# A change to a kernel

A Trainium2 kernel in raw Bass. Each change is traced through the code before it is run; then its result is given, and at the end why.

## The inputs

From the reference program:

~~~python
kernel_name = 'mk_flamingo_gated_d1_seqx_r8_f0e491'
~~~

The reference program's inputs, by name, type and shape:

~~~text
x: float32 [4, 256, 256]
ctx_512: float32 [4, 256, 64]
g_xattn: float32 [1]
g_ffn: float32 [1]
L0_xattn_q_norm_w: float32 [256]
L0_xattn_k_norm_w: float32 [64]
L0_xattn_w_out: float32 [256, 256]
L0_ffn_wq: float32 [256, 2048]
L0_ffn_bq: float32 [2048]
L0_ffn_wk: float32 [256, 2048]
L0_ffn_bk: float32 [2048]
L0_ffn_wv: float32 [256, 2048]
L0_ffn_bv: float32 [2048]
L0_ffn_wo: float32 [2048, 256]
L0_ffn_bo: float32 [256]
L0_ffn_ln1_w: float32 [256]
L0_ffn_ln1_b: float32 [256]
L0_ffn_ln2_w: float32 [256]
L0_ffn_ln2_b: float32 [256]
L0_ffn_w_gate: float32 [256, 4]
L0_ffn_we1: float32 [4, 256, 256]
L0_ffn_be1: float32 [4, 256]
L0_ffn_we2: float32 [4, 256, 256]
L0_ffn_be2: float32 [4, 256]
~~~

## The kernel

This version passes the check below. Parts that the changes do not touch are left out, as marked.

~~~python
from contextlib import ExitStack
import numpy as np
import concourse.bass as bass
from concourse import mybir
F32 = mybir.dt.float32
F32R = mybir.dt.float32r
BF16 = mybir.dt.bfloat16
I32 = mybir.dt.int32
ALU = mybir.AluOpType
ACT = mybir.ActivationFunctionType
AX = mybir.AxisListType
P = 128
B, S, D = 4, 256, 256
NT = B * S // P
KT = D // P
XH, XG, XD = 16, 4, 16
XS = 8
XP = 12
VP, VZ = 128, 96
H, HD = 16, 128
NP = H // 2
U = 2 * B
NU = NP * U
LEAD = 6
E, I, IT = 4, 256, 2
NE = E * IT
WE_CUT = (KT * E * I + NE * D) // NP
BIG = 1e30
EPS = 1e-5
RSQRT_SEED = 1597463007.0
C_ID, C_MASK, C_XCOS, C_XSIN, C_RCOSQ, C_RSINQ, C_RCOSK, C_RSINK, C_TIE = 0, 128, 384, 416, 448, 704, 960, 1216, 1472
C_END = 1488
B_BQ, B_BK, B_L1W, B_L1B, B_L2W, B_L2B, B_BE1, B_END = 0, 16, 32, 34, 36, 38, 40, 48
R_QW, R_KW, R_BO, R_GX, R_GF, R_END = 0, 256, 320, 576, 577, 578
W_Q, W_K, W_V = 0, 1, 2
def build_kernel(nc, x, ctx_in, cst, cols, rows, bv, wqkv, wo, w_out_t, w_gate, be2, we, out):
    with ExitStack() as stack:
        def sb(name, shape, dt=F32):
            return stack.enter_context(nc.sbuf_tensor(name, shape, dt))
        def ps(name, shape=(P, 512), dt=F32):
            return stack.enter_context(nc.psum_tensor(name, list(shape), dt))
        def sem(name):
            return stack.enter_context(nc.semaphore(name))
# ... lines 44 to 55 left out
        hL = sb("hL", [P, KT, NT * P], F32R)
# ... lines 57 to 73 left out
        QT = room[:, 0:4 * NT * P].rearrange("p (c n) -> p c n", c=4)
        V = sb("V", [P, NT, 256])
        sm = sb("sm", [P, 2, 384])
        nm = sb("nm", [P, 2, 2])
        rs = sb("rs", [P, 2, 2])
        PR = sb("PR", [P, 2, 512])
        PTs = sb("PTs", [P, 2, 512])
# ... lines 81 to 89 left out
        we2L = weL[:, 2048:4096].rearrange("p (e n) -> p e n", e=NE)
        G = sb("G", [P, 2, 512])
        GH = o_parts[:, :, :].rearrange("p m (k n) -> p m k n", k=IT)
        GL = qk_parts[:, :, :].rearrange("p m (k n) -> p m k n", k=IT)
        gate = sb("gate", [P, 512])
        combT = sb("combT", [E, NT, P])
        qn = sb("qn", [P, 2, D])
        kpack = V[:, :, :].rearrange("p t n -> p (t n)").bitcast(BF16).rearrange("p (n s d) -> p n s d", s=XS, d=XD)
        qpack = sb("qpack", [P, 2, 2, 8, XS, XD], BF16)
        kT = sb("kT", [P, B, XG, 256], BF16)
        qT = qk_room[:, :, :].rearrange("p a n -> p (a n)").bitcast(BF16).rearrange("p (x t h n) -> p x t h n", x=2, t=2, h=8)
        v_slots = room[:, VZ:VZ + NT * XG * VP].rearrange("p (n d) -> p n d", d=VP)
        oT = V[:, 0:2, :]
        WC = sb("WC", [P, 2, 2, P])
        WS = sb("WS", [P, 2, 2, P])
        qf, qf2, qr = G[:, 0, 0:256], G[:, 0, 256:512], G[:, 1, 0:256]
        on = sb("on", [P, 2, D])
        onT = sb("onT", [P, KT, 2, P])
        nxm = sb("nxm", [P, 2, 4])
        rden = sb("rden", [P, 2, 2, 4])
        WKC = sb("WKC", [P, 2, 64])
        WKS = sb("WKS", [P, 2, 64])
        kf = yacc[:, 0:2, :].rearrange("p t n -> p (t n)").rearrange("p (t n) -> p t n", t=NT)
        kf2 = yacc[:, 2:4, :].rearrange("p t n -> p (t n)").rearrange("p (t n) -> p t n", t=NT)
        kr = yacc[:, 4:6, :].rearrange("p t n -> p (t n)").rearrange("p (t n) -> p t n", t=NT)
        nh = sb("nh", [P, 2, D])
        hT = sm[:, :, :].rearrange("p a n -> p (a n)")[:, 0:512].rearrange("p (k n) -> p k n", k=KT)
        bank = [ps(f"bank{n}") for n in range(8)]
        S_B = bank[0:2]
        PT_B = bank[2:4]
        O_B = bank[4:6]
        M_B = bank[6:8]
        ident = cst_sb[:, C_ID:C_ID + P]
        ident_bf = bf_sb[:, 0:P]
        mask_bf = bf_sb[:, P:2 * P]
        names = """d_x0 d_x1 d_x2 d_x3 d_ctx d_cst d_rope d_cols d_rows d_bv d_wout d_small d_wqkv d_wo d_we d_sw0 d_sw1 d_out
        bf_ready dve_seq pool_seq ssk_done wtab_ready va_ready qn_ready q_parts qpack_ready kpack_ready
        m6_pe m7_pe m6_free m7_free s_pe s_max s_exp pt_pe pt_copy_act pt_copy_dve pv_pe oT_ready o_pe o_done tanh_done
        nh_ready yacc_init hT_ready hH_ready h_ready we_half we_ready
        wqk_ready wqk_half wqk_bias wv_ready wv_half wo_ready wo_half b_recip c_gmax c_gexp c_gdiff chunk_pe chunk_f chunk_cos chunk_sw rope_done
        b_s b_max b_exp b_norm b_pt b_ptcopy b_pv b_oH b_oL b_wo b_yadd v_pe v_ready
        c_nh c_tr c_hT c_hH c_h c_logit c_comb c_combT_pe c_combT c_be c_init c_mid c_gelu c_gH c_gL c_exp_pe c_acc c_fin"""
        s = {n: sem(n) for n in names.split()}
        def wait(eng, name, value):
            eng.wait_ge(s[name], value)
        x_v = x.rearrange("b (t p) d -> p (b t) d", p=P)
        ctx_v = ctx_in.rearrange("b (t p) d -> p (b t) d", p=P)
        out_v = out.rearrange("b (t p) d -> p (b t) d", p=P)
        def piece(k):
            g, j = divmod(k, 3)
            return (g, 0, [4 * g + n for n in range(4)]) if j == 0 else (g, 1, [4 * g + 2 * (j - 1) + n for n in range(2)])
# ... lines 141 to 148 left out
        NPX = XP * B
        def copied_by_act(p):
            return p % 3 != 0
        def copier(p):
            by_act = [copied_by_act(n) for n in range(p + 1)]
            return ("pt_copy_act", sum(by_act)) if by_act[p] else ("pt_copy_dve", p + 1 - sum(by_act))
        def steps(eng, step, peeled=1):
            for j in range(U):
                step(0, j)
            with eng.Fori(1, NP - peeled) as i:
                for j in range(U):
                    step(i, j)
            for i in range(NP - peeled, NP):
                for j in range(U):
                    step(i, j)
            for j in range(4):
                step(NP, j)
        def unit(i, j, lag):
            if not isinstance(i, int):
                return True
            return 0 <= U * i + j - lag < NU
        def chunk_at(j):
            return (j + LEAD) % 4, (j + LEAD) // 4 % 2
        def v_event(i, j):
            return j % 2 == 1 and (not isinstance(i, int) or (i < NP and 2 < B * i + (j + 3) // 2 < B * NP))
        def pt_copy(eng, p):
            eng.wait_ge(s["pt_pe"], p + 1)
            if p >= 2:
                eng.wait_ge(s["pv_pe"], p - 1)
            copy = eng.tensor_copy if eng is nc.vector else eng.copy
            copy(PTs[:, p % 2, :], PT_B[p % 2][:, :]).then_inc(s[copier(p)[0]], 1)
        h2T = qk_room[:, :, :].rearrange("p a n -> p (a n)").rearrange("p (k n) -> p k n", k=KT)
        second_nh = (nh, on)
        def output_bank(m):
            return bank[5 if isinstance(m, int) and m == NU // 2 - 1 else 7]
        def out_bank(m, hf):
            return bank[(6, 2)[m % 2] + hf]
# ... lines 186 to 207 left out
            def swap(n, q):
                sp.wait_ge(s["chunk_f"], n + 1)
                sp.dma_start(qk_sw[0:64, q, :], qk_f[64:128, q, :]).then_inc(s[f"d_sw{q}"], 16)
                sp.dma_start(qk_sw[64:128, q, :], qk_f[0:64, q, :]).then_inc(s[f"d_sw{q}"], 16)
            for n in range(LEAD):
                swap(n, n % 2)
            def step(i, j):
                if unit(i, j, -LEAD):
                    swap(U * i + j + LEAD, j % 2)
# ... lines 217 to 222 left out
        def _(pool):
            seq = [0]
            def link(ins):
                seq[0] += 1
                ins.then_inc(s["pool_seq"], 1)
                pool.wait_ge(s["pool_seq"], seq[0])
# ... lines 229 to 233 left out
                def table(col, heads):
                    return cst_sb[:, col + t * XD:col + (t + 1) * XD].unsqueeze(1).to_broadcast([P, heads, XD])
# ... lines 236 to 275 left out
            def low_qk(c, p):
                r, k = divmod(c, 2)
                col = B_BQ + 16 * k + 2 * p + r
                pool.tensor_copy(qk_bias[:, c:c + 1], cols_sb[:, bass.ds(col, 1)]).then_inc(s["wqk_bias"], 1)
                pool.wait_ge(s["wqk_half"], 4 * p + c + 1)
                pool.tensor_tensor(wqkL[:, c], stg[:, k, :, r * HD:(r + 1) * HD], wqkH[:, c].bitcast(F32),
                                   ALU.subtract).then_inc(s["wqk_ready"], 1)
            def low_v(p):
                pool.wait_ge(s["wv_half"], p + 1)
                pool.tensor_tensor(wvL[:, :, :], stg[:, W_V, :, :], wvH[:, :, :].bitcast(F32), ALU.subtract).then_inc(s["wv_ready"], 1)
            def low_o(p):
                pool.wait_ge(s["wo_half"], p + 1)
                pool.tensor_tensor(woL[:, :, :], stgo[:, :, :], woH[:, :, :].bitcast(F32), ALU.subtract).then_inc(s["wo_ready"], 1)
            prep(0, 0)
            prep(0, 1)
            pool.wait_ge(s["d_ctx"], 16)
            for b in range(B):
                if b == 0:
                    pool.wait_ge(s["va_ready"], 1)
                pool.tensor_copy(v_slots[:, 2 * XG * b:2 * XG * (b + 1), 0:XD], ctx_sb[:, 2 * b:2 * b + 2, :].rearrange("p t (g d) -> p (t g) d", d=XD)).then_inc(s["va_ready"], 1)
            prep(1, 0)
            prep(1, 1)
# ... lines 298 to 303 left out
            for c in range(4):
                r, k = divmod(c, 2)
                pool.tensor_copy(wqkH[:, c], stg[:, k, :, r * HD:(r + 1) * HD]).then_inc(s["wqk_half"], 1)
                low_qk(c, 0)
            pool.tensor_copy(wvH[:, :, :], stg[:, W_V, :, :]).then_inc(s["wv_half"], 1)
# ... lines 309 to 312 left out
            def hidden_low(b):
                pool.wait_ge(s["hH_ready"], b + 1)
                cut = slice(256 * b, 256 * (b + 1))
                pool.tensor_tensor(hL[:, :, cut], hT[:, :, :], hH[:, :, cut].bitcast(F32), ALU.subtract).then_inc(s["h_ready"], 1)
                pool.wait_ge(s["nh_ready"], b + 1)
                y = yacc[:, 2 * b:2 * b + 2, :]
                pool.tensor_tensor(y, y, rows_sb[:, R_BO:R_BO + D].unsqueeze(1).to_broadcast([P, 2, D]), ALU.add).then_inc(s["yacc_init"], 1)
            def rope_sin(sw_count, q, k):
                pool.wait_ge(s[f"d_sw{q}"], sw_count)
                col = C_RSINK if k else C_RSINQ
                v = qk_sw[:, q, :].rearrange("p (b t) -> p b t", b=2)
                pool.tensor_tensor(v, v, cst_sb[:, col:col + 256].unsqueeze(1).to_broadcast([P, 2, 256]), ALU.mult).then_inc(s["chunk_sw"], 1)
            for b in range(B - 1):
                hidden_low(b)
            pool.wait_ge(s["d_rope"], 16)
            for n in range(LEAD):
                rope_sin(32 * (n // 2 + 1), n % 2, n % 2)
                if n == 1:
                    hidden_low(B - 1)
            def step(i, j):
                more = not (isinstance(i, int) and i >= NP - 1)
                if more and j < 4:
                    low_qk(j, i + 1)
                if j == 3 and not (isinstance(i, int) and (i == 0 or i >= NP)):
                    low_o(i)
                if more and j == 4:
                    low_v(i + 1)
                if j == 7 and not (isinstance(i, int) and i >= NP):
                    pool.wait_ge(s["we_half"], i + 1)
                    cut = bass.ds(WE_CUT * i, WE_CUT)
                    pool.tensor_tensor(weL[:, cut], stge[:, :], weH[:, cut].bitcast(F32), ALU.subtract).then_inc(s["we_ready"], 1)
                if unit(i, j, -LEAD):
                    rope_sin(32 * (4 * i + (j + LEAD) // 2 + 1), j % 2, j % 2)
            steps(pool, step)
            def hidden_low2(b):
                pool.wait_ge(s["c_hH"], b + 1)
                cut = slice(256 * b, 256 * (b + 1))
                pool.tensor_tensor(hL[:, :, cut], h2T[:, :, cut], hH[:, :, cut].bitcast(F32), ALU.subtract).then_inc(s["c_h"], 1)
            def middle_low(n):
                pool.wait_ge(s["c_gH"], n + 1)
                pool.tensor_tensor(GL[:, (n // 2) % 2, n % 2, :], G[:, n % 2, :], GH[:, (n // 2) % 2, n % 2, :].bitcast(F32),
                                   ALU.subtract).then_inc(s["c_gL"], 1)
            hidden_low2(0)
            hidden_low2(1)
# ... lines 357 to 361 left out
        def _(act):
# ... lines 363 to 370 left out
            def q_evac(b, X, t):
                n = m6["Q", b, X, t]
                act.wait_ge(s["m6_pe"], n + 1)
                act.activation(qT[:, X, t, :, :].rearrange("p h n -> p (h n)"), bank_bf[0][:, :], ACT.Copy).then_inc(s["m6_free"], 1)
            def o_evac(b):
                act.wait_ge(s["m6_pe"], m6["OT", b] + 1)
                act.activation(onT[:, :, :, :].rearrange("p k t n -> p (k t n)"), bank[6][:, :], ACT.Copy).then_inc(s["m6_free"], 1)
            def h_high(b):
                act.wait_ge(s["hT_ready"], b + 1)
                act.activation(hH[:, :, 256 * b:256 * (b + 1)], hT[:, :, :], ACT.Copy).then_inc(s["hH_ready"], 1)
            def oT_evac(m):
                act.wait_ge(s["pv_pe"], 3 * m + 3)
                if m >= 2:
                    act.wait_ge(s["o_pe"], m - 1)
                act.activation(oT[:, m % 2, :], bank[4][:, 0:256], ACT.Copy).then_inc(s["oT_ready"], 1)
            q_evac(0, 0, 0)
            q_evac(0, 0, 1)
# ... lines 388 to 415 left out
            o_evac(B - 1)
            def chunk_out(n, q, c, guard):
                act.wait_ge(s["chunk_pe"], n + 1)
                if guard:
                    act.wait_ge(s["rope_done"], n - 1)
                act.activation(qk_f[:, q, :], O_B[q][:, :], ACT.Identity, bias=qk_bias[:, c:c + 1]).then_inc(s["chunk_f"], 1)
            act.wait_ge(s["wqk_bias"], 4)
            for n in range(LEAD):
                if n == 3:
                    h_high(B - 1)
                chunk_out(n, n % 2, n % 4, n >= 2)
            def step(i, j):
                T = U * i + j
                q = j % 2
                more = not (isinstance(i, int) and i >= NP - 1)
                if unit(i, j, 0):
                    act.wait_ge(s["b_max"], T + 1)
                    if unit(i, j, 2):
                        act.wait_ge(s["b_pt"], T - 1)
                    for t in range(2):
                        a, e = ((0, P), (P, 3 * P))[t]
                        ins = act.activation(PR[:, q, a:e], sm[:, q, a:e], ACT.Exp, bias=nm[:, q, t:t + 1], scale=-1.0,
                                             accum_out=rs[:, q, t:t + 1])
                        ins.then_inc(s["b_exp"], 1)
                if unit(i, j, -LEAD):
                    if 2 <= j < 6:
                        act.wait_ge(s["wqk_bias"], 4 * (i + 1) + j - 2 + 1)
                    chunk_out(T + LEAD, q, chunk_at(j)[0], True)
                if unit(i, j, 1):
                    act.wait_ge(s["b_pt"], T)
                    if unit(i, j, 3):
                        act.wait_ge(s["b_pv"], T - 2)
                    act.activation(PTs[:, 1 - q, 0:384], bank[2][:, 0:384], ACT.Copy).then_inc(s["b_ptcopy"], 1)
                if unit(i, j, 2):
                    act.wait_ge(s["b_pv"], T - 1)
                    if unit(i, j, 6):
                        act.wait_ge(s["b_wo"], 4 * i + (j - 2) // 2 - 1)
                    act.activation(oH[:, ((j - 2) // 2) % 2, q, :], bank[3][:, 0:256], ACT.Copy).then_inc(s["b_oH"], 1)
                if more and j < 4:
                    if j == 0:
                        act.wait_ge(s["d_wqkv"], 16 * (i + 2))
                    r, k = divmod(j, 2)
                    act.activation(wqkH[:, j], stg[:, k, :, r * HD:(r + 1) * HD], ACT.Copy).then_inc(s["wqk_half"], 1)
                if j == 3 and not (isinstance(i, int) and (i == 0 or i >= NP)):
                    act.wait_ge(s["d_wo"], 16 * (i + 1))
                    act.wait_ge(s["b_wo"], 4 * i)
                    act.activation(woH[:, :, :], stgo[:, :, :], ACT.Copy).then_inc(s["wo_half"], 1)
                if more and j == 4:
                    act.wait_ge(s["v_pe"], 4 * i + 4)
                    act.activation(wvH[:, :, :], stg[:, W_V, :, :], ACT.Copy).then_inc(s["wv_half"], 1)
                if j == 0 and not (isinstance(i, int) and (i == 0 or i >= NP)):
                    act.wait_ge(s["we_ready"], i)
                    act.dma_start(stge[:, :], we[bass.ds(i, 1)].rearrange("a p n -> (a p) n")).then_inc(s["d_we"], 16)
                if j == 5 and not (isinstance(i, int) and (i == 0 or i >= NP - 1)):
                    act.wait_ge(s["wo_ready"], i + 1)
                    act.dma_start(stgo[:, :, :], wo[bass.ds(i + 1, 1)].rearrange("a p w n -> (a p) w n")).then_inc(s["d_wo"], 16)
                if j == 6 and not (isinstance(i, int) and i >= NP):
                    act.wait_ge(s["d_we"], 16 * (i + 1))
                    act.activation(weH[:, bass.ds(WE_CUT * i, WE_CUT)], stge[:, :], ACT.Copy).then_inc(s["we_half"], 1)
                if j == 6 and not (isinstance(i, int) and i >= NP - 2):
                    act.wait_ge(s["wqk_ready"], 4 * (i + 2))
                    act.wait_ge(s["wv_ready"], i + 2)
                    act.dma_start(stg[:, :, :, :], wqkv[bass.ds(i + 2, 1)].rearrange("a p w k n -> (a p) w k n")).then_inc(s["d_wqkv"], 16)
            steps(act, step, 2)
            def hidden_high2(b):
                act.wait_ge(s["c_hT"], b + 1)
                act.activation(hH[:, :, 256 * b:256 * (b + 1)], h2T[:, :, 256 * b:256 * (b + 1)], ACT.Copy).then_inc(s["c_hH"], 1)
            hidden_high2(0)
            hidden_high2(1)
            act.wait_ge(s["b_wo"], NU // 2)
            for n in range(2 * NE):
                if n in (2, 4):
# ... lines 488 to 504 left out
        def _(dve):
            seq = [0]
            def link(ins):
                seq[0] += 1
                ins.then_inc(s["dve_seq"], 1)
                dve.wait_ge(s["dve_seq"], seq[0])
            def rsqrt_seed(v, y, t):
                link(dve.tensor_scalar(t.bitcast(I32), v.bitcast(I32), 1, None, ALU.logical_shift_right))
                link(dve.tensor_scalar(y.bitcast(I32), t.bitcast(I32), -1.0, RSQRT_SEED, ALU.mult, ALU.add))
            def rsqrt_step(v, y, t):
                link(dve.scalar_tensor_tensor(t, y, -0.5, y, ALU.mult, ALU.mult))
                link(dve.tensor_tensor(t, t, v, ALU.mult))
                link(dve.scalar_tensor_tensor(y, t, 1.5, y, ALU.add, ALU.mult))
            def rsqrt(v, y, t):
                rsqrt_seed(v, y, t)
                for _ in range(3):
                    rsqrt_step(v, y, t)
# ... lines 522 to 524 left out
            SM = lambda a, n: small[:, a:a + n]
            q_scale = lambda n: 32 + n if n < 2 else 54 + n
            def stats(first, last):
                for t in range(first, last):
                    if t % 2 == 0:
                        dve.wait_ge(s[f"d_x{t // 2}"], 16)
                    ins = dve.bn_stats(bnst[:, t, :], x_sb[:, t, :])
                link(ins)
                for t in range(first, last):
                    ins = dve.bn_aggr(mv[:, t, :], bnst[:, t, :])
                link(ins)
# ... lines 536 to 540 left out
            def norm_q(b):
                if b:
                    dve.wait_ge(s["q_parts"], 2 * b)
                for t in range(2):
                    n = 2 * b + t
                    ins = dve.tensor_scalar(qn[:, t, :], x_sb[:, n, :], mv[:, n, 0:1], small[:, q_scale(n):q_scale(n) + 1], ALU.subtract, ALU.mult)
                ins.then_inc(s["qn_ready"], 1)
# ... lines 548 to 570 left out
            def pack(b, X):
                dve.wait_ge(s["q_parts"], 2 * b + X + 1)
                v = qpack[:, X, :, :, :, :].rearrange("p t h s d -> p (t h) s d")
                dve.tensor_copy(v[:, :, 1, :], v[:, :, 0, :])
                dve.tensor_copy(v[:, :, 2, :], v[:, :, 0, :])
                dve.tensor_copy(v[:, :, 4, :], v[:, :, 3, :])
                dve.tensor_copy(v[:, :, 5, :], v[:, :, 3, :])
                dve.tensor_copy(v[:, :, 7, :], v[:, :, 6, :]).then_inc(s["qpack_ready"], 1)
            def k_out(b):
                dve.wait_ge(s["m7_pe"], m7["K", b] + 1)
                dve.tensor_copy(kT[:, b, :, :].rearrange("p g n -> p (g n)"), bank_bf[1][:, :]).then_inc(s["m7_free"], 1)
# ... lines 582 to 591 left out
            def norm_out(m):
                b, g = divmod(m, XG)
                dve.wait_ge(s["o_pe"], m + 1)
                if g == 0 and b:
                    dve.wait_ge(s["m6_pe"], m6["OT", b - 1] + 1)
                o = bank[5][:, 0:256].rearrange("p (t h d) -> p t h d", t=2, h=4)
                r = rden[:, m % 2, :, :]
                dve.reciprocal(r.unsqueeze(3), o[:, :, :, XD:XD + 1]).then_inc(s["o_done"], 1)
                dve.wait_ge(s["o_done"], 2 * m + 1)
                ins = dve.tensor_tensor(on[:, :, 64 * g:64 * (g + 1)].rearrange("p t (h d) -> p t h d", d=XD), o[:, :, :, 0:XD],
                                        r.unsqueeze(3).to_broadcast([P, 2, 4, XD]), ALU.mult)
                ins.then_inc(s["o_done"], 1)
            def residual(b, phase):
                v, y, w = SM(112, 4), SM(116, 4), SM(120, 4)
                xb = x_sb[:, 2 * b:2 * b + 2, :]
                if phase == 0:
                    dve.wait_ge(s["m7_pe"], m7["PJ", b] + 1)
                    dve.wait_ge(s["tanh_done"], 1)
                    ins = dve.scalar_tensor_tensor(xb.rearrange("p t n -> p (t n)"), bank[7][:, :], small[:, 96:97],
                                                   xb.rearrange("p t n -> p (t n)"), ALU.mult, ALU.add)
                    ins.then_inc(s["m7_free"], 1)
                if phase == 1:
                    dve.wait_ge(s["m7_free"], m7["PJ", b] + 1)
                    for t in range(2):
                        ins = dve.bn_stats(bnst[:, t, :], x_sb[:, 2 * b + t, :])
                    link(ins)
                    for t in range(2):
                        ins = dve.bn_aggr(mv[:, 2 * b + t, :], bnst[:, t, :])
                    link(ins)
                if phase == 2:
                    dve.tensor_scalar(v[:, 0:2], mv[:, 2 * b:2 * b + 2, 1], EPS, None, ALU.add)
                    link(dve.tensor_scalar(v[:, 2:4], mv[:, 2 * b:2 * b + 2, 1], 1.0 + EPS, EPS * EPS, ALU.mult, ALU.add))
                    rsqrt_seed(v, y, w)
                if 3 <= phase <= 5:
                    rsqrt_step(v, y, w)
                if phase == 5:
                    for t in range(2):
                        n = 2 * b + t
                        ins = dve.tensor_scalar(yacc[:, n, :], x_sb[:, n, :], mv[:, n, 0:1], y[:, t:t + 1], ALU.subtract, ALU.mult)
                    if b:
                        dve.wait_ge(s["m7_pe"], m7["NT", b - 1] + 1)
                    for t in range(2):
                        n = 2 * b + t
                        ins = dve.tensor_scalar(nh[:, t, :], x_sb[:, n, :], mv[:, n, 0:1], y[:, 2 + t:3 + t], ALU.subtract, ALU.mult)
                    ins.then_inc(s["nh_ready"], 1)
            def affine(b, dst, bank_n, w, bias):
                for k in range(KT):
                    ins = dve.tensor_scalar(dst[:, k, :], bank[bank_n][:, 256 * k:256 * (k + 1)], cols_sb[:, w + k:w + k + 1],
                                            cols_sb[:, bias + k:bias + k + 1], ALU.mult, ALU.add)
                return ins
            def hidden_t(b):
                dve.wait_ge(s["m7_pe"], m7["NT", b] + 1)
                if b == 0:
                    dve.wait_ge(s["d_cols"], 16)
                else:
                    dve.wait_ge(s["h_ready"], b)
                ins = affine(b, hT, 7, B_L1W, B_L1B)
                ins.then_inc(s["m7_free"], 1)
                dve.wait_ge(s["m7_free"], m7["NT", b] + 1)
                dve.memset(small[:, 110:111], 0.0).then_inc(s["hT_ready"], 1)
# ... lines 652 to 683 left out
            def rope_cos(n, q, c, cols_):
                dve.wait_ge(s["chunk_f"], n + 1)
                col = C_RCOSK if c % 2 else C_RCOSQ
                dve.tensor_tensor(QT[:, c, cols_].rearrange("p (b t) -> p b t", b=2), qk_f[:, q, :].rearrange("p (b t) -> p b t", b=2),
                                  cst_sb[:, col:col + 256].unsqueeze(1).to_broadcast([P, 2, 256]), ALU.mult).then_inc(s["chunk_cos"], 1)
            def rope_add(n, q, c, cols_):
                dve.wait_ge(s["chunk_sw"], n + 1)
                dve.wait_ge(s["chunk_cos"], n + 1)
                dve.tensor_tensor(QT[:, c, cols_], QT[:, c, cols_], qk_sw[:, q, :], ALU.add).then_inc(s["rope_done"], 1)
            def v_out(m, b, p):
                dve.wait_ge(s["v_pe"], m + 1)
                bias = bv_sb[:, bass.ds(256 * p, 256)].unsqueeze(1).to_broadcast([P, 2, 256])
                dve.tensor_tensor(V[:, 2 * b:2 * b + 2, :], bank[6][:, :].rearrange("p (t n) -> p t n", t=2), bias, ALU.add).then_inc(s["v_ready"], 1)
            groups = (slice(0, 512), slice(512, 1024))
            dve.wait_ge(s["d_bv"], 16)
            dve.wait_ge(s["d_rope"], 16)
            residual(B - 1, 0)
            residual(B - 1, 1)
            rope_cos(0, 0, 0, groups[0])
            v_out(0, 0, 0)
            for phase in (2, 3, 4, 5):
                residual(B - 1, phase)
            rope_cos(1, 1, 1, groups[0])
            rope_add(0, 0, 0, groups[0])
            hidden_t(B - 1)
            rope_add(1, 1, 1, groups[0])
            v_out(1, 1, 0)
            rope_cos(2, 0, 2, groups[0])
            rope_add(2, 0, 2, groups[0])
            v_out(2, 2, 0)
            rope_cos(3, 1, 3, groups[0])
            rope_add(3, 1, 3, groups[0])
            for n in range(4, LEAD):
                rope_cos(n, n % 2, n % 4, groups[1])
            dve.wait_ge(s["h_ready"], B)
            dve.wait_ge(s["yacc_init"], B)
            def second_norm(b, phase, batches=1):
                n = 2 * batches
                v, y, w = SM(100, n), SM(104, n), SM(108, n)
                if phase == 0:
                    dve.wait_ge(s["b_yadd"], NU // 2 - B + b + batches)
                    for t in range(n):
                        ins = dve.bn_stats(bnst[:, t, :], yacc[:, 2 * b + t, :])
# ... lines 727 to 743 left out
            def second_t(b):
                dve.wait_ge(s["c_tr"], b + 1)
                affine(b, h2T[:, :, 256 * b:256 * (b + 1)], 4, B_L2W, B_L2B).then_inc(s["c_hT"], 1)
            def o_low(T, j):
                dve.wait_ge(s["b_oH"], T - 1)
                h = oH[:, ((j - 2) // 2) % 2, j % 2, :]
                dve.tensor_tensor(oL[:, ((j - 2) // 2) % 2, j % 2, :], bank[3][:, 0:256], h.bitcast(F32), ALU.subtract).then_inc(s["b_oL"], 1)
            extra = {61: [(0, 0), (0, 1)], 62: [(0, 2), (0, 3)], 63: [(0, 4), (0, 5)],
                     64: [(1, 0), (1, 1)], 65: [(0, -1), (1, 2), (1, 3), (1, 4), (1, 5)], 66: [(1, -1)]}
            def step(i, j):
                T = U * i + j
                q = j % 2
                if unit(i, j, 0):
                    dve.wait_ge(s["b_s"], T + 1)
                    if unit(i, j, 2):
                        dve.wait_ge(s["b_exp"], 2 * (T - 1))
                    dve.memset(small[:, 111:112], 0.0)
                    dve.tensor_tensor_reduce(sm[:, q, 0:P], S_B[q][:, 0:P], cst_sb[:, C_MASK + P:C_MASK + 256], 1.0, 3e38,
                                             ALU.add, ALU.min, nm[:, q, 0:1])
                    dve.tensor_tensor_reduce(sm[:, q, P:3 * P], S_B[q][:, P:3 * P], cst_sb[:, C_MASK:C_MASK + 256], 1.0, 3e38,
                                             ALU.add, ALU.min, nm[:, q, 1:2]).then_inc(s["b_max"], 1)
                if unit(i, j, -4):
                    rope_add(T + 4, q, j % 4, groups[(j + 4) // 4 % 2])
                last = isinstance(i, int) and i == NP
                if unit(i, j, 2) and last:
                    o_low(T, j)
                if last:
                    for b, phase in extra.get(T, []):
                        second_t(b) if phase < 0 else second_norm(b, phase)
                m = (j + 2) // 2
                if j % 2 == 0 and (not isinstance(i, int) or (2 < B * i + m < B * NP)):
                    v_out(B * i + m, m % B, i + m // B)
                if j % 2 == 1 and unit(i, j, 5):
                    m = (j - 5) // 2
                    dve.wait_ge(s["b_wo"], B * i + m + 1)
                    b = m % B
                    y = yacc[:, 2 * b:2 * b + 2, :].rearrange("p t n -> p (t n)")
                    dve.tensor_tensor(y, y, output_bank(B * i + m)[:, :], ALU.add).then_inc(s["b_yadd"], 1)
                if unit(i, j, 0):
                    dve.wait_ge(s["b_exp"], 2 * (T + 1))
                    dve.reciprocal(rs[:, q, :], rs[:, q, :]).then_inc(s["b_recip"], 1)
                    dve.wait_ge(s["b_recip"], T + 1)
                    dve.tensor_scalar(PR[:, q, 0:P], PR[:, q, 0:P], rs[:, q, 0:1], None, ALU.mult)
                    dve.tensor_scalar(PR[:, q, P:3 * P], PR[:, q, P:3 * P], rs[:, q, 1:2], None, ALU.mult).then_inc(s["b_norm"], 1)
                if unit(i, j, -LEAD):
                    c, g = chunk_at(j)
                    rope_cos(T + LEAD, q, c, groups[g])
                if unit(i, j, 2) and not last:
                    o_low(T, j)
                for b, phase in extra.get(T, []) if isinstance(i, int) and not last else []:
                    second_t(b) if phase < 0 else second_norm(b, phase)
            steps(dve, step)
            for phase in range(6):
                second_norm(2, phase, 2)
# ... lines 798 to 803 left out
            link(dve.tensor_reduce(Gt(96, 8), V3(0), AX.X, ALU.max))
            dve.tensor_tensor(V3(32), V3(0), Gt(96, 8).unsqueeze(2).to_broadcast([P, NT, E]), ALU.subtract).then_inc(s["c_gmax"], 1)
            dve.wait_ge(s["c_gexp"], 1)
            link(dve.tensor_reduce(Gt(104, 8), V3(64), AX.X, ALU.add))
# ... lines 808 to 827 left out
            link(dve.tensor_reduce(Gt(384, 8), V3(216), AX.X, ALU.add))
            dve.tensor_tensor(Gt(392, 8), Gt(384, 8), Gt(376, 8), ALU.subtract).then_inc(s["c_gdiff"], 1)
            dve.wait_ge(s["c_gexp"], 2)
            link(dve.tensor_scalar(Gt(248, 8), Gt(400, 8), 1.0, None, ALU.add))
# ... lines 832 to 862 left out
        def _(pe):
# ... lines 864 to 866 left out
            def k_turn(b):
                if b:
                    pe.wait_ge(s["m7_free"], b)
                for g in range(XG):
                    for t in range(2):
                        ins = pe.transpose(bank_bf[1][:, (2 * g + t) * P:(2 * g + t + 1) * P],
                                           kpack[:, (2 * b + t) * XG + g, :, :].rearrange("p s d -> p (s d)"), ident_bf)
                ins.then_inc(s["m7_pe"], 1)
            def q_turn(b, X, t):
                n = m6["Q", b, X, t]
                pe.wait_ge(s["qpack_ready"], 2 * b + X + 1)
                if n:
                    pe.wait_ge(s["m6_free"], n)
                for h in range(8):
                    ins = pe.transpose(bank_bf[0][:, h * P:(h + 1) * P], qpack[:, X, t, h, :, :].rearrange("p s d -> p (s d)"), ident_bf)
                ins.then_inc(s["m6_pe"], 1)
            def out_turn(b):
                n = m6["OT", b]
                pe.wait_ge(s["o_done"], 2 * XG * (b + 1))
                pe.wait_ge(s["m6_free"], n)
                for k in range(KT):
                    for t in range(2):
                        ins = pe.transpose(bank[6][:, (2 * k + t) * P:(2 * k + t + 1) * P], on[:, t, k * P:(k + 1) * P], ident)
                ins.then_inc(s["m6_pe"], 1)
            def out_project(b):
                n = m7["PJ", b]
                pe.wait_ge(s["m6_free"], m6["OT", b] + 1)
                pe.wait_ge(s["m7_free"], n)
                if b == 0:
                    pe.wait_ge(s["d_wout"], 16)
                for t in range(2):
                    for k in range(KT):
                        ins = pe.matmul(bank[7][:, 256 * t:256 * (t + 1)], onT[:, k, t, :], w_out_sb[:, k, :], start=(k == 0), stop=(k == 1))
                ins.then_inc(s["m7_pe"], 1)
            def norm_turn(b):
                n = m7["NT", b]
                pe.wait_ge(s["nh_ready"], b + 1)
                pe.wait_ge(s["m7_free"], n)
                for k in range(KT):
                    for t in range(2):
                        ins = pe.transpose(bank[7][:, (2 * k + t) * P:(2 * k + t + 1) * P], nh[:, t, k * P:(k + 1) * P], ident)
                ins.then_inc(s["m7_pe"], 1)
# ... lines 909 to 921 left out
            def x_turn(p):
                pe.wait_ge(s["s_exp"], p + 1)
                if p >= 2:
                    pe.wait_ge(s[copier(p - 2)[0]], copier(p - 2)[1])
                for n in range(4):
                    ins = pe.transpose(PT_B[p % 2][:, n * P:(n + 1) * P], PR[:, p % 2, n * P:(n + 1) * P], ident)
                ins.then_inc(s["pt_pe"], 1)
# ... lines 929 to 944 left out
            def o_turn(m):
                pe.wait_ge(s["oT_ready"], m + 1)
                if m:
                    pe.wait_ge(s["o_done"], 2 * m)
                for t in range(2):
                    ins = pe.transpose(bank[5][:, t * P:(t + 1) * P], oT[:, m % 2, t * P:(t + 1) * P], ident)
                ins.then_inc(s["o_pe"], 1)
# ... lines 952 to 957 left out
            for p in range(NPX + 3):
# ... lines 959 to 975 left out
                if p >= 3:
                    x_values(p - 3)
            def three(outp, pairs):
                n = 3 * len(pairs)
                m = 0
                for (aH, aL), (bH, bL) in pairs:
                    for l, r in ((aH, bL), (aL, bH), (aH, bH)):
                        ins = pe.matmul(outp, l, r, start=(m == 0), stop=(m == n - 1))
                        m += 1
                return ins
            def project_qk(n, q, c, g, guard):
                if guard:
                    pe.wait_ge(s["chunk_f"], n - 1)
                cut = slice(512 * g, 512 * (g + 1))
                three(O_B[q][:, :], [((wqkH[:, c, k, :], wqkL[:, c, k, :]), (hH[:, k, cut], hL[:, k, cut])) for k in range(KT)]).then_inc(s["chunk_pe"], 1)
            def project_v(m, b, guard):
                if guard:
                    pe.wait_ge(s["v_ready"], m)
                for t in range(2):
                    cut = slice((2 * b + t) * P, (2 * b + t + 1) * P)
                    ins = three(bank[6][:, 256 * t:256 * (t + 1)], [((hH[:, k, cut], hL[:, k, cut]), (wvH[:, k, :], wvL[:, k, :])) for k in range(KT)])
                ins.then_inc(s["v_pe"], 1)
            pe.wait_ge(s["h_ready"], 2)
            pe.wait_ge(s["wqk_ready"], 4)
            pe.wait_ge(s["oT_ready"], NPX // 3)
# ... lines 1001 to 1012 left out
            def scores(i, j):
                T = U * i + j
                b, r = j // 2, j % 2
                pe.wait_ge(s["rope_done"], U * i + 4 * (j // 4) + 2 * r + 2)
                if unit(i, j, 2):
                    pe.wait_ge(s["b_max"], T - 1)
                kt_ = QT[:, 2 * r + 1, 256 * b:256 * (b + 1)]
                pe.matmul(S_B[j % 2][:, 0:P], QT[:, 2 * r, 256 * b:256 * b + P], kt_[:, 0:P], start=True, stop=True)
                pe.matmul(S_B[j % 2][:, P:3 * P], QT[:, 2 * r, 256 * b + P:256 * (b + 1)], kt_, start=True, stop=True).then_inc(s["b_s"], 1)
            project_v(2, 2, True)
            scores(0, 0)
            pe.wait_ge(s["m7_free"], len(M7))
            pe.wait_ge(s["h_ready"], B)
            for n in range(4, LEAD):
                project_qk(n, n % 2, n % 4, 1, True)
            def step(i, j):
                T = U * i + j
                q = j % 2
                early = isinstance(i, int) and (T == 0 or T > NU - LEAD)
                if unit(i, j, 0) and not early:
                    scores(i, j)
                if isinstance(i, int) and NU - LEAD <= T < NU - 1:
                    scores(*divmod(T + 1, U))
                if unit(i, j, -LEAD):
                    if 2 <= j < 6:
                        pe.wait_ge(s["wqk_ready"], 4 * (i + 1) + j - 2 + 1)
                    c, g = chunk_at(j)
                    project_qk(T + LEAD, q, c, g, True)
                if unit(i, j, 1):
                    pe.wait_ge(s["b_norm"], T)
                    if unit(i, j, 2):
                        pe.wait_ge(s["b_ptcopy"], T - 1)
                    for n in range(3):
                        ins = pe.transpose(bank[2][:, n * P:(n + 1) * P], PR[:, 1 - q, n * P:(n + 1) * P], ident)
                    ins.then_inc(s["b_pt"], 1)
                if unit(i, j, 2):
                    u = (j - 2) % U
                    b, r = u // 2, u % 2
                    pe.wait_ge(s["b_ptcopy"], T - 1)
                    pe.wait_ge(s["v_ready"], 4 * i + (j - 2) // 2 + 1)
                    if unit(i, j, 3):
                        pe.wait_ge(s["b_oL"], T - 2)
                    pe.matmul(bank[3][:, 0:256], V[:, 2 * b, r * HD:(r + 1) * HD], PTs[:, q, 0:256], start=True, stop=False)
                    pe.matmul(bank[3][:, P:256], V[:, 2 * b + 1, r * HD:(r + 1) * HD], PTs[:, q, 256:384], start=False, stop=True).then_inc(s["b_pv"], 1)
                if v_event(i, j):
                    m = (j + 3) // 2
                    pe.wait_ge(s["wv_ready"], i + m // B + 1)
                    project_v(B * i + m, m % B, True)
                if j % 2 == 0 and unit(i, j, 4):
                    mo = (j - 4) // 2
                    pe.wait_ge(s["b_oL"], 8 * i + 2 * mo + 2)
                    pe.wait_ge(s["wo_ready"], i + mo // 4 + 1)
                    if not (isinstance(i, int) and (i == 0 and mo == 0 or B * i + mo == NU // 2 - 1)):
                        pe.wait_ge(s["b_yadd"], 4 * i + mo)
                    for t in range(2):
                        ins = three(output_bank(B * i + mo)[:, 256 * t:256 * (t + 1)],
                                    [((oH[:, mo % 2, r, t * P:(t + 1) * P], oL[:, mo % 2, r, t * P:(t + 1) * P]), (woH[:, r, :], woL[:, r, :])) for r in range(2)])
                    ins.then_inc(s["b_wo"], 1)
            def second_turn(b):
                pe.wait_ge(s["c_nh"], b + 1)
                if b:
                    pe.wait_ge(s["c_hT"], b)
                for k in range(KT):
                    for t in range(2):
                        ins = pe.transpose(bank[4][:, (2 * k + t) * P:(2 * k + t + 1) * P], second_nh[b % 2][:, t, k * P:(k + 1) * P], ident)
                ins.then_inc(s["c_tr"], 1)
            def step_and_turns(i, j):
                step(i, j)
                if isinstance(i, int) and i == NP and j in (1, 3):
                    second_turn(j // 2)
            steps(pe, step_and_turns)
            def middle_part(n, first, size):
                c, m = divmod(n, NE)
                cut = slice(512 * c + first, 512 * c + first + size)
                return three(bank[n % 2][:, first:first + size],
                             [((we1H[:, k, m * P:(m + 1) * P], we1L[:, k, m * P:(m + 1) * P]), (hH[:, k, cut], hL[:, k, cut])) for k in range(KT)])
            def middle(n):
                if n >= 2:
                    pe.wait_ge(s["c_gelu"], n - 1)
                if n == NE:
                    pe.wait_ge(s["c_h"], B)
                middle_part(n, 0, 512).then_inc(s["c_mid"], 1)
            def expert_out(m):
                c, e = divmod(m, E)
                pe.wait_ge(s["c_gL"], 2 * m + 2)
                if m < 2:
                    pe.wait_ge(s["b_yadd"], NU // 2)
                for hf in range(2):
                    if m >= 2:
# ... lines 1102 to 1151 left out
    def angles(width):
        inv = f(1.0) / f(10000.0) ** (np.arange(0, width, 2, dtype=f) / f(width))
        a = np.arange(S, dtype=f)[:, None] * inv[None, :].astype(f)
        return np.cos(a).astype(f), np.sin(a).astype(f)
# ... lines 1156 to 1160 left out
    scale = f(-1.0 / np.sqrt(HD))
# ... lines 1162 to 1168 left out
def kernel(**inputs):
# ... lines 1170 to 1173 left out
    def kxn(m, n):
        return m.reshape(n, P, *m.shape[1:]).swapaxes(0, 1)
    def col(v):
        return v.reshape(-1, P).T
    def pairs(m):
        return m.reshape(KT, P, NP, 256).transpose(2, 1, 0, 3)
# ... lines 1180 to 1198 left out
    for name, v in arrays.items():
        args.append(nc.dram_tensor(name, v.shape, mybir.dt.from_np(v.dtype), kind="ExternalInput").ap())
    args.append(nc.dram_tensor("out_y", (B, S, D), F32, kind="ExternalOutput").ap())
# ... lines 1202 to 1205 left out
~~~

## The check

Each version is built for the chip and then run in the instruction-level simulator with its race detector on. The run must end, and the outputs must be finite and agree with the reference within bounds. A version can fail by a data race, a semaphore race, a deadlock, NaN or inf, wrong values, a read of memory that it has not written, or a refusal by the build. The simulator fills memory that was never written with NaN and refuses most reads of bytes that still belong to an earlier tile. The race detector takes semaphore waits and drains, with what follows from them, as order. Queue order serves between TensorE's matmuls and transposes, except in the row-tile case below; on another engine it does not order a compute instruction's write after an earlier compute instruction's read, whatever the distance. It also counts as data races, when nothing orders them, two engines on one PSUM bank and 32-partition quadrant, reads included; two matmuls from different row tiles of one tiling mode into one bank and quadrant; and two Pool instructions in which different Q7 cores both read or both write the same 16 partitions, the cores being counted from each operand's start partition. A wait on an engine's compute instruction covers its earlier compute instructions. Most reads of SBUF or PSUM bytes last written under another tensor's name are refused, padding included.

## Change 1, to the kernel above

~~~diff
--- before.py
+++ after.py
@@ -93,27 +93,34 @@
         GL = qk_parts[:, :, :].rearrange("p m (k n) -> p m k n", k=IT)
         gate = sb("gate", [P, 512])
         combT = sb("combT", [E, NT, P])
-        qn = sb("qn", [P, 2, D])
         kpack = V[:, :, :].rearrange("p t n -> p (t n)").bitcast(BF16).rearrange("p (n s d) -> p n s d", s=XS, d=XD)
-        qpack = sb("qpack", [P, 2, 2, 8, XS, XD], BF16)
-        kT = sb("kT", [P, B, XG, 256], BF16)
         qT = qk_room[:, :, :].rearrange("p a n -> p (a n)").bitcast(BF16).rearrange("p (x t h n) -> p x t h n", x=2, t=2, h=8)
         v_slots = room[:, VZ:VZ + NT * XG * VP].rearrange("p (n d) -> p n d", d=VP)
         oT = V[:, 0:2, :]
-        WC = sb("WC", [P, 2, 2, P])
-        WS = sb("WS", [P, 2, 2, P])
         qf, qf2, qr = G[:, 0, 0:256], G[:, 0, 256:512], G[:, 1, 0:256]
         on = sb("on", [P, 2, D])
         onT = sb("onT", [P, KT, 2, P])
         nxm = sb("nxm", [P, 2, 4])
         rden = sb("rden", [P, 2, 2, 4])
-        WKC = sb("WKC", [P, 2, 64])
-        WKS = sb("WKS", [P, 2, 64])
         kf = yacc[:, 0:2, :].rearrange("p t n -> p (t n)").rearrange("p (t n) -> p t n", t=NT)
         kf2 = yacc[:, 2:4, :].rearrange("p t n -> p (t n)").rearrange("p (t n) -> p t n", t=NT)
         kr = yacc[:, 4:6, :].rearrange("p t n -> p (t n)").rearrange("p (t n) -> p t n", t=NT)
         nh = sb("nh", [P, 2, D])
         hT = sm[:, :, :].rearrange("p a n -> p (a n)")[:, 0:512].rearrange("p (k n) -> p k n", k=KT)
+        with ExitStack() as early:
+            def early_sb(name, shape, dt=F32):
+                return early.enter_context(nc.sbuf_tensor(name, shape, dt))
+            kT = early_sb("kT", [P, B, XG, 256], BF16)
+            qpack = early_sb("qpack", [P, 2, 2, 8, XS, XD], BF16)
+            WC = early_sb("WC", [P, 2, 2, P])
+            WS = early_sb("WS", [P, 2, 2, P])
+            qn = early_sb("qn", [P, 2, D])
+            WKC = early_sb("WKC", [P, 2, 64])
+            WKS = early_sb("WKS", [P, 2, 64])
+        VH = sb("VH", [P, NT, 256], F32R)
+        VL = sb("VL", [P, NT, 256], F32R)
+        PTH = sb("PTH", [P, 2, 384], F32R)
+        PTL = sb("PTL", [P, 2, 384], F32R)
         bank = [ps(f"bank{n}") for n in range(8)]
         S_B = bank[0:2]
         PT_B = bank[2:4]
@@ -127,7 +134,7 @@
         m6_pe m7_pe m6_free m7_free s_pe s_max s_exp pt_pe pt_copy_act pt_copy_dve pv_pe oT_ready o_pe o_done tanh_done
         nh_ready yacc_init hT_ready hH_ready h_ready we_half we_ready
         wqk_ready wqk_half wqk_bias wv_ready wv_half wo_ready wo_half b_recip c_gmax c_gexp c_gdiff chunk_pe chunk_f chunk_cos chunk_sw rope_done
-        b_s b_max b_exp b_norm b_pt b_ptcopy b_pv b_oH b_oL b_wo b_yadd v_pe v_ready
+        b_s b_max b_exp b_norm b_pt b_ptH b_ptL b_pv b_oH b_oL b_wo b_yadd v_pe v_ready vH_ready v_split
         c_nh c_tr c_hT c_hH c_h c_logit c_comb c_combT_pe c_combT c_be c_init c_mid c_gelu c_gH c_gL c_exp_pe c_acc c_fin"""
         s = {n: sem(n) for n in names.split()}
         def wait(eng, name, value):
@@ -324,13 +331,24 @@
                 pool.tensor_tensor(v, v, cst_sb[:, col:col + 256].unsqueeze(1).to_broadcast([P, 2, 256]), ALU.mult).then_inc(s["chunk_sw"], 1)
             for b in range(B - 1):
                 hidden_low(b)
+            def v_low(m, b):
+                pool.wait_ge(s["vH_ready"], m + 1)
+                t = slice(2 * b, 2 * b + 2)
+                pool.tensor_tensor(VL[:, t, :], V[:, t, :], VH[:, t, :].bitcast(F32), ALU.subtract).then_inc(s["v_split"], 1)
             pool.wait_ge(s["d_rope"], 16)
             for n in range(LEAD):
                 rope_sin(32 * (n // 2 + 1), n % 2, n % 2)
                 if n == 1:
                     hidden_low(B - 1)
+                if n == 3:
+                    v_low(0, 0)
+                    v_low(1, 1)
+            v_low(2, 2)
             def step(i, j):
                 more = not (isinstance(i, int) and i >= NP - 1)
+                m = (j + 1) // 2
+                if j % 2 == 1 and (not isinstance(i, int) or 2 < B * i + m < B * NP):
+                    v_low(B * i + m, m % B)
                 if more and j < 4:
                     low_qk(j, i + 1)
                 if j == 3 and not (isinstance(i, int) and (i == 0 or i >= NP)):
@@ -419,11 +437,18 @@
                 if guard:
                     act.wait_ge(s["rope_done"], n - 1)
                 act.activation(qk_f[:, q, :], O_B[q][:, :], ACT.Identity, bias=qk_bias[:, c:c + 1]).then_inc(s["chunk_f"], 1)
+            def v_high(m, b):
+                act.wait_ge(s["v_ready"], m + 1)
+                act.activation(VH[:, 2 * b:2 * b + 2, :], V[:, 2 * b:2 * b + 2, :], ACT.Copy).then_inc(s["vH_ready"], 1)
             act.wait_ge(s["wqk_bias"], 4)
             for n in range(LEAD):
                 if n == 3:
                     h_high(B - 1)
                 chunk_out(n, n % 2, n % 4, n >= 2)
+                if n == 3:
+                    v_high(0, 0)
+                    v_high(1, 1)
+            v_high(2, 2)
             def step(i, j):
                 T = U * i + j
                 q = j % 2
@@ -441,16 +466,23 @@
                     if 2 <= j < 6:
                         act.wait_ge(s["wqk_bias"], 4 * (i + 1) + j - 2 + 1)
                     chunk_out(T + LEAD, q, chunk_at(j)[0], True)
+                if unit(i, j, 0):
+                    act.wait_ge(s["b_recip"], T + 1)
+                    act.activation(PR[:, q, 0:P], PR[:, q, 0:P], ACT.Identity, scale=rs[:, q, 0:1])
+                    act.activation(PR[:, q, P:3 * P], PR[:, q, P:3 * P], ACT.Identity, scale=rs[:, q, 1:2]).then_inc(s["b_norm"], 1)
                 if unit(i, j, 1):
                     act.wait_ge(s["b_pt"], T)
                     if unit(i, j, 3):
                         act.wait_ge(s["b_pv"], T - 2)
-                    act.activation(PTs[:, 1 - q, 0:384], bank[2][:, 0:384], ACT.Copy).then_inc(s["b_ptcopy"], 1)
+                    act.activation(PTH[:, 1 - q, :], bank[2][:, 0:384], ACT.Copy).then_inc(s["b_ptH"], 1)
                 if unit(i, j, 2):
                     act.wait_ge(s["b_pv"], T - 1)
                     if unit(i, j, 6):
                         act.wait_ge(s["b_wo"], 4 * i + (j - 2) // 2 - 1)
                     act.activation(oH[:, ((j - 2) // 2) % 2, q, :], bank[3][:, 0:256], ACT.Copy).then_inc(s["b_oH"], 1)
+                m = (j + 2) // 2
+                if j % 2 == 0 and (not isinstance(i, int) or 2 < B * i + m < B * NP):
+                    v_high(B * i + m, m % B)
                 if more and j < 4:
                     if j == 0:
                         act.wait_ge(s["d_wqkv"], 16 * (i + 2))
@@ -704,10 +736,10 @@
             for phase in (2, 3, 4, 5):
                 residual(B - 1, phase)
             rope_cos(1, 1, 1, groups[0])
+            v_out(1, 1, 0)
             rope_add(0, 0, 0, groups[0])
             hidden_t(B - 1)
             rope_add(1, 1, 1, groups[0])
-            v_out(1, 1, 0)
             rope_cos(2, 0, 2, groups[0])
             rope_add(2, 0, 2, groups[0])
             v_out(2, 2, 0)
@@ -748,6 +780,9 @@
                 dve.wait_ge(s["b_oH"], T - 1)
                 h = oH[:, ((j - 2) // 2) % 2, j % 2, :]
                 dve.tensor_tensor(oL[:, ((j - 2) // 2) % 2, j % 2, :], bank[3][:, 0:256], h.bitcast(F32), ALU.subtract).then_inc(s["b_oL"], 1)
+            def p_low(T, q):
+                dve.wait_ge(s["b_ptH"], T)
+                dve.tensor_tensor(PTL[:, 1 - q, :], bank[2][:, 0:384], PTH[:, 1 - q, :].bitcast(F32), ALU.subtract).then_inc(s["b_ptL"], 1)
             extra = {61: [(0, 0), (0, 1)], 62: [(0, 2), (0, 3)], 63: [(0, 4), (0, 5)],
                      64: [(1, 0), (1, 1)], 65: [(0, -1), (1, 2), (1, 3), (1, 4), (1, 5)], 66: [(1, -1)]}
             def step(i, j):
@@ -765,6 +800,8 @@
                 if unit(i, j, -4):
                     rope_add(T + 4, q, j % 4, groups[(j + 4) // 4 % 2])
                 last = isinstance(i, int) and i == NP
+                if unit(i, j, 1) and last:
+                    p_low(T, q)
                 if unit(i, j, 2) and last:
                     o_low(T, j)
                 if last:
@@ -782,12 +819,11 @@
                 if unit(i, j, 0):
                     dve.wait_ge(s["b_exp"], 2 * (T + 1))
                     dve.reciprocal(rs[:, q, :], rs[:, q, :]).then_inc(s["b_recip"], 1)
-                    dve.wait_ge(s["b_recip"], T + 1)
-                    dve.tensor_scalar(PR[:, q, 0:P], PR[:, q, 0:P], rs[:, q, 0:1], None, ALU.mult)
-                    dve.tensor_scalar(PR[:, q, P:3 * P], PR[:, q, P:3 * P], rs[:, q, 1:2], None, ALU.mult).then_inc(s["b_norm"], 1)
                 if unit(i, j, -LEAD):
                     c, g = chunk_at(j)
                     rope_cos(T + LEAD, q, c, groups[g])
+                if unit(i, j, 1) and not last:
+                    p_low(T, q)
                 if unit(i, j, 2) and not last:
                     o_low(T, j)
                 for b, phase in extra.get(T, []) if isinstance(i, int) and not last else []:
@@ -1019,6 +1055,7 @@
                 kt_ = QT[:, 2 * r + 1, 256 * b:256 * (b + 1)]
                 pe.matmul(S_B[j % 2][:, 0:P], QT[:, 2 * r, 256 * b:256 * b + P], kt_[:, 0:P], start=True, stop=True)
                 pe.matmul(S_B[j % 2][:, P:3 * P], QT[:, 2 * r, 256 * b + P:256 * (b + 1)], kt_, start=True, stop=True).then_inc(s["b_s"], 1)
+            pe.wait_ge(s["h_ready"], 3)
             project_v(2, 2, True)
             scores(0, 0)
             pe.wait_ge(s["m7_free"], len(M7))
@@ -1041,19 +1078,23 @@
                 if unit(i, j, 1):
                     pe.wait_ge(s["b_norm"], T)
                     if unit(i, j, 2):
-                        pe.wait_ge(s["b_ptcopy"], T - 1)
+                        pe.wait_ge(s["b_ptL"], T - 1)
                     for n in range(3):
                         ins = pe.transpose(bank[2][:, n * P:(n + 1) * P], PR[:, 1 - q, n * P:(n + 1) * P], ident)
                     ins.then_inc(s["b_pt"], 1)
                 if unit(i, j, 2):
                     u = (j - 2) % U
                     b, r = u // 2, u % 2
-                    pe.wait_ge(s["b_ptcopy"], T - 1)
-                    pe.wait_ge(s["v_ready"], 4 * i + (j - 2) // 2 + 1)
+                    pe.wait_ge(s["b_ptL"], T - 1)
+                    pe.wait_ge(s["v_split"], 4 * i + (j - 2) // 2 + 1)
                     if unit(i, j, 3):
                         pe.wait_ge(s["b_oL"], T - 2)
-                    pe.matmul(bank[3][:, 0:256], V[:, 2 * b, r * HD:(r + 1) * HD], PTs[:, q, 0:256], start=True, stop=False)
-                    pe.matmul(bank[3][:, P:256], V[:, 2 * b + 1, r * HD:(r + 1) * HD], PTs[:, q, 256:384], start=False, stop=True).then_inc(s["b_pv"], 1)
+                    cut = slice(r * HD, (r + 1) * HD)
+                    for t, c, outp in ((0, slice(0, 256), bank[3][:, 0:256]), (1, slice(256, 384), bank[3][:, P:256])):
+                        for v, p in ((VH, PTL), (VL, PTH), (VH, PTH)):
+                            ins = pe.matmul(outp, v[:, 2 * b + t, cut], p[:, q, c], start=(t == 0 and p is PTL),
+                                            stop=(t == 1 and v is VH and p is PTH))
+                    ins.then_inc(s["b_pv"], 1)
                 if v_event(i, j):
                     m = (j + 3) // 2
                     pe.wait_ge(s["wv_ready"], i + m // B + 1)
~~~

### Trace

1. The hunks in order.
 - Allocation: `kT`, `qpack`, `WC`, `WS`, `qn`, `WKC`, `WKS` move into a nested stack that closes. `VH`, `VL`, `PTH`, `PTL` (F32R) follow it.
 - Semaphores: `b_ptcopy` goes; `b_ptH`, `b_ptL`, `vH_ready`, `v_split` come.
 - Pool: `v_low` writes `VL`, in the prologue and in the step.
 - ACT: `v_high` writes `VH`. It also scales `PR` in place and writes `PTH` from bank 2.
 - DVE: `v_out(1,1,0)` moves up. `p_low` writes `PTL`. The `PR` scaling and its `b_recip` wait leave.
 - PE: a wait `h_ready >= 3`; transposes and PV wait on `b_ptL`; PV waits on `v_split` and becomes six matmuls in bank 3.

2. Bytes per partition. `kT` is 4·4·256·2 = 8192; `qpack` 8192; `WC` and `WS` 2048 each; `qn` 2048; `WKC` and `WKS` 512 each: 23552. The new set is 8192+8192+3072+3072 = 22528. The peak does not grow. With stack placement `VH` lies in `kT`'s range, `VL` in `qpack`'s, and `PTH` and `PTL` over `WC`, `WS` and `qn`.

3. Is `kT` still in use when `VH` is first written? `v_high(0,0)` waits `v_ready >= 1`. DVE signals that after `v_pe >= 1`, and PE signals that from `project_v(0)`, which stands after the `for p in range(NPX + 3)` loop with all the cross scores. Both the PE reads and the DVE writes of `kT` are therefore finished. `VL` follows `vH_ready`; `PTH` follows `b_pt`; `PTL` follows `b_ptH`. The other new tensors reach `qpack` and the tables, and their uses belong to the same cross phase, ahead of the loop's end. The body of `x_scores` and the table work in `prep` are left out.

4. Is any new tensor read before it is written under its own name? `v_high` and `v_low` cover tiles 2b and 2b+1 over all 256 columns before PV waits on `v_split`. `PTH[:, 1-q, :]` and `PTL[:, 1-q, :]` are full 384-wide writes, and PV reads `[:, q, 0:384]` one step later, the same slot. The old name's contents are never read.

5. Counts for V. DVE `v_out` at even j has m = 4i+(j+2)/2, and ACT uses the same m and guard. Pool at odd j has m = 4i+(j+1)/2.
 - First: ACT i=0, j=4 gives 3; Pool i=0, j=5 gives 3, after prologue values 0, 1, 2.
 - Middle: i=3, ACT j=0 gives 13 and Pool j=1 gives 13.
 - Last: i=7, ACT j=4 and Pool j=5 give 31; 32 is skipped by all.
 PV at (i,j) wants `v_split` of 4i+(j-2)//2+1. Pool supplies that at step j-3 or earlier, so no step is short.

6. Can `v_out(m)` overwrite `V` while Pool still reads m-4? `v_out` needs `v_pe >= m+1`. `project_v` runs on PE at odd j with m = 4i+(j+3)//2, after the PV wait of that step. At j=1, m=4i+2 and the wait was `v_split >= 4i`, while 4i-1 is needed. At j=3, 4i+1 against 4i. It is covered, and the ACT reads lie below the Pool ones.

7. Can `v_high(m)` overwrite `VH` under PE? Its chain reaches PE's `project_v(m)` at step j-1. PV for m-4 used units 2m-8 and 2m-7, the latter equal to 8i+j-5, against unit 8i+j-3 already issued before that projection. `VL` inherits the same chain.

8. PR on ACT. The exp writes `PR` and `rs` and increments `b_exp` twice. DVE waits `b_exp >= 2*(T+1)`, takes the reciprocal and increments `b_recip`. ACT waits `b_recip >= T+1` before the scaling, so the same-engine read after write is ordered through DVE. `b_norm` sits on the second activation and covers the first. The next exp in this slot waits `b_pt >= T-1`, behind `b_norm`, so the write of `rs` after ACT's own earlier read is ordered too.

9. Bank 2. PE transposes, ACT reads after `b_pt`, DVE reads after `b_ptH >= T`, and PE's next transposes wait `b_ptL >= T-1`. Three engines in sequence, never two at once; the Trainium skill's PSUM page counts reads against reads as collisions too. Slot reuse: ACT waits `b_pv >= T-2`, which is the PV of unit T-3, and `PTL` gets that through `b_ptH`.

10. Bank 3. The first of six has `start` (t=0, `PTL`) over columns 0:256. The t=1 matmuls have no start and accumulate in 128:256 where the bits are set. Only the final one stops. hi·lo + lo·hi + hi·hi is the pattern of `three`. `VH` is stationary at 128 columns, and the moving operands are 256 and 128 wide, F32R on both sides.

11. Does the loop deadlock? ACT step T: exp needs DVE's `b_max` and PE step T-1. `chunk_out(T+6)` needs `rope_done >= T+5`, given by DVE's `rope_add(T+4)` early in step T. Then comes `b_recip`; DVE reaches it after `v_out` (PE step T-1) and the yadd (PE step T-1). PE step T-1 needs `b_norm >= T-1` from ACT step T-2 and `b_ptL >= T-2` from DVE step T-2. `p_low` stands after the reciprocal and waits ACT's `b_ptH` of step T, which needs PE's transposes at T, which need `b_norm >= T` from ACT step T-1. `v_high` at T needs `v_out` of DVE step T, placed ahead of the reciprocal. Pool's `v_low` needs ACT one step back. No cycle. At i=NP, T=64, DVE runs `p_low` before `o_low`, and ACT and PE still have lag-1 work.

12. Prologue. `v_out(1)` now precedes `rope_add(0)` and `hidden_t(3)`. It needs `project_v(1)`, whose place on PE is left out. What could block it is bounded: `scores` is defined later, projections 0 to 3 need at most `chunk_f >= 2`, and `chunk_out(0)` and `(1)` have no `rope_done` guard. `norm_turn(3)` needs `nh_ready`, already issued in phase 5. The moved line used to give PE, through `v_ready >= 2` and `hidden_t`'s `h_ready` wait, the order for `hL` of batch 2. The new `pe.wait_ge(s["h_ready"], 3)` supplies it, and Pool's `hidden_low(2)` is earlier than any new wait. Pool's `v_low(0)` and `(1)` follow `hidden_low(3)`, so `h_ready >= 4` is not held up; ACT's `v_high` calls wait only on early DVE work.

13. The removed DVE wait on `b_recip` also separated the `small[:, 111:112]` memsets. At T, DVE waits `b_exp >= 2*(T+1)`; ACT's exp waited `b_max`, which covers memset T. The yadd chain is ordered by PE's `b_yadd` waits, QT reuse by `b_s` and `rope_done`. What `b_norm` used to convey of DVE up to the reciprocal still arrives through `b_recip`.

14. Operands. `p_low` has one PSUM and one SBUF input. Pool touches only SBUF. ACT's `scale=rs[...]` is a [P,1] pointer. `Identity` without a bias takes a default whose handling is not printed. Semaphore names stay below the 256 on the core, of which some are reserved.

15. No fault is found. The riskiest access is `VH` over `kT`'s bytes, closed by `act.wait_ge(s["v_ready"], m + 1)` behind `v_pe`. The next is the moved `v_out(1)`, closed by the unguarded first two chunks, with the hidden PE order as the residual doubt. The forecast is a pass.

Verdict before the run: it passes the check (chance of passing: 80 in 100).

### Result

The version passed the check.

## Why change 1 passed

A near version failed with a data race:

~~~text
RaceCondition: Single-core race (core 0)
READ(hL) without proper synchronization with prior op WRITE(hL) which is Pool instruction #138, but this READ is only synchronized with Pool instructions through #136.
Prior Instruction I-397 :  PL TensorTensor wait:S[hH_ready]>=3 out=[dt.float32r@hL_set+512:[[2048, 128], [1024, 2], [1, 256]]] in=[dt.float32@sm_set:[[768, 128], [1, 512]], dt.float32@hH_set+512:[[2048, 128], [1024, 2], [1, 256]]] op=AluOpType.subtract  update:S[h_ready]++1
[cut]
~~~

From that version to this one:

~~~diff
--- before.py
+++ after.py
@@ -1056,4 +1056,5 @@
                 pe.matmul(S_B[j % 2][:, 0:P], QT[:, 2 * r, 256 * b:256 * b + P], kt_[:, 0:P], start=True, stop=True)
                 pe.matmul(S_B[j % 2][:, P:3 * P], QT[:, 2 * r, 256 * b + P:256 * (b + 1)], kt_, start=True, stop=True).then_inc(s["b_s"], 1)
+            pe.wait_ge(s["h_ready"], 3)
             project_v(2, 2, True)
             scores(0, 0)
~~~

The easiest place to break is the prologue read of `hL`. `project_v(2, 2, True)` reads batch 2 of `hL`, columns 512 to 767, which Pool's `hidden_low(2)` writes and signals as the third `h_ready`. PE's earlier visible wait is only `h_ready >= 2`.

In the kernel before the change the third count reached PE indirectly. `v_out(1, 1, 0)` stood after `hidden_t(B - 1)`, which waits `dve.wait_ge(s["h_ready"], b)` with b = 3, and `project_v(2, 2, True)` waits `v_ready >= 2`. The change moves `v_out(1, 1, 0)` ahead of `hidden_t(B - 1)`, so `v_ready >= 2` no longer implies that wait.

`pe.wait_ge(s["h_ready"], 3)` before the projection restores the order. The near version differs by this line alone. Its message names the prior write as Pool #138, waiting `hH_ready>=3` and writing `hL_set+512`, which is `hidden_low(2)`; the reader was ordered only through #136, likely the batch 1 subtraction. The reader is cut from the message, but is likely the second matmul of `project_v(2, 2, True)`, the first there to read `hL`: in `three` the first takes `hH` with `wvL`.

The rule comes from the check and the message: a read on one engine needs a semaphore chain from the write on another. Program order within each engine gives none across engines; the architecture page of the Trainium skill also says that the engines synchronize only through semaphores.

On a chip. No chip run of this version is shown, and a pass in the simulator leaves that open.

The trace in hindsight. The forecast was right. Step 12 decided it: it saw that the moved `v_out(1, 1, 0)` used to carry the `h_ready` order to PE, and that `pe.wait_ge(s["h_ready"], 3)` supplies it. The near run confirms exactly that. Steps 3 and 12 rested partly on left-out lines, the place of `project_v(0)` and `project_v(1)` on PE and the table work in `prep`; step 2 assumed stack placement, and step 14 left the default bias of `Identity` open. The pass settles these for the simulator: the build accepted the kernel, the prologue did not hang and no read met another tensor's bytes.

To carry over. When a line that signals a semaphore moves ahead of a wait on the same engine, list what a consumer of that signal learned through the wait, and check that each such fact reaches the consumer some other way before its first read.
